# A change to a kernel

A Trainium2 kernel in raw Bass. Each change is traced through the code before it is run; then its result is given, and at the end why.

## The inputs

From the reference program:

~~~python
kernel_name = 'mk_conv_attn_hybrid_d2_conv_nchw256_r4_436eb7'
~~~

The reference program's inputs, by name, type and shape:

~~~text
x: float32 [16, 64, 16, 16]
L0_conv_W1: float32 [64, 64]
L0_conv_b1: float32 [64]
L0_conv_Wl: float32 [9, 256, 128]
L0_conv_bl: float32 [9, 128]
L0_conv_Wr: float32 [9, 256, 128]
L0_conv_Wf: float32 [128, 256]
L0_conv_bf: float32 [256]
L0_conv_W2: float32 [64, 64]
L0_conv_b2: float32 [64]
L1_attn_W_in: float32 [64, 256]
L1_attn_b_in: float32 [256]
L1_attn_W_conv: float32 [128, 128]
L1_attn_b_conv: float32 [128]
L1_attn_A_log: float32 [128, 16]
L1_attn_W_bc: float32 [128, 32]
L1_attn_b_bc: float32 [32]
L1_attn_W_dt: float32 [128, 128]
L1_attn_b_dt: float32 [128]
L1_attn_W_out: float32 [128, 64]
L1_attn_b_out: float32 [64]
L1_ffn_Wr: float32 [64, 8]
L1_ffn_br: float32 [8]
L1_ffn_ln_g: float32 [8, 64]
L1_ffn_ln_b: float32 [8, 64]
L1_ffn_W1: float32 [8, 64, 256]
L1_ffn_b1: float32 [8, 256]
L1_ffn_W2: float32 [8, 256, 64]
L1_ffn_b2: float32 [8, 64]
~~~

## The kernel

This version passes the check below. Parts that the changes do not touch are left out, as marked.

~~~python
import concourse.bass as bass
from concourse import mybir
from contextlib import ExitStack
B, D, HW = 16, 64, 256
HALF = B // 2
G = HALF
T = 2 * HW
HID, NODES, NE = 128, 64, 9
NODE = {"A": (0, 32), "B": (32, 48), "C": (48, 64)}
EDGES = [("A", "B"), ("B", "A"), ("A", "C"), ("C", "A"), ("B", "C"), ("C", "B"), ("A", "A"), ("B", "B"), ("C", "C")]
INNER, ST = 128, 16
BLK = INNER // ST
NBLK = INNER // BLK
SLOTS = NBLK // 2
CHUNKS = 4
BY_PE = (8, 9, 10, 11, 12, 13, 14, 15)
EXP, FH = 8, 256
KC = FH // 128
PAIRS = EXP // 2
NROWS = EXP * KC + NE + 2 + 1 + 1 + 1 + PAIRS + 1 + EXP + EXP
EPS = 1e-5
R, _at = {}, 0
for _name, _n in (("b1", EXP * KC), ("bl", NE), ("b_in", 2), ("b_conv", 1), ("b_dt", 1),
                  ("b_out", 1), ("b2", PAIRS), ("cb2", 1), ("ln_g", EXP), ("ln_b", EXP)):
# ... lines 25 to 32 left out
prep1 cols_ev wmt_ev a_exp a_neg a_selx prep2 wz bz b1c wbr ffn_g ffn_h ffn_l
cen1 sq1 var1 ln1 rs1 xn1 z_mm g_mm xc sg
dtz_mm b_mm c_rep_mm sp_abs sp_exp sp_ln sp_relu cs dt u dt_out u_out dt_in0 dt_in1 dhi dlo dt_pe u_in0 u_in1 u_in2 u_in3 col0 aexp
bm scan cm ysum
yg po t1 cen2 sq2 var2 ln2 rs2 lnq rq tn xn2 xh2 xl2
lg lgb m1 dd ex s1 ms1 o1 e2 m2 s2 s2r ms2 o2 den rden num wt wn vhi vlo wtr wtc wb_mm wb
f1 gl f2 me acc fold ev fin k_fold out_sem""".split()
# ... lines 40 to 42 left out
def build(nc, x, cW1, cb1, Wl, bl, Wr, Wf, bf, cW2, cb2, W_in, b_in, W_conv, b_conv, A_log, W_bc, b_bc,
# ... lines 44 to 48 left out
    dt_dram = nc.dram_tensor("dt_scratch", (2, BLK, NBLK, T), fp32, kind="Internal").ap()
    u_dram = nc.dram_tensor("u_scratch", (2, BLK, NBLK, T), fp32, kind="Internal").ap()
    ctx = ExitStack()
    with ctx:
        def sb(name, shape, dt=fp32):
            return ctx.enter_context(nc.sbuf_tensor(name, shape, dt))
        S = {n: ctx.enter_context(nc.semaphore(n)) for n in SEMS}
        def since(eng, name, count):
            if count <= 0:
                return
            eng.wait_ge(S[name], count)
        def so_far(g, ahead):
            return min(g + ahead, G)
# ... lines 62 to 72 left out
        ident = sb("ident", [128, 128])
# ... lines 74 to 76 left out
        gsel = sb("gsel", [128, NBLK])
        mask8 = sb("mask8", [128, BLK])
        selS = sb("selS", [128, 4, 32])
        selW = sb("selW", [2 * EXP, PAIRS, 128], f32r)
        foldm = sb("foldm", [128, 64])
        rank = sb("rank", [128, 4, EXP])
        selD = sb("selD", [128, len(BY_PE), 128], f32r)
        D2 = sb("D2", [128, T], f32r)
# ... lines 85 to 97 left out
        Aneg = sb("Aneg", [128, NBLK])
        Aexp = sb("Aexp", [128, NBLK])
# ... lines 100 to 107 left out
        W2s = sb("W2s", [128, EXP, KC, D])
        b1c = sb("b1c", [128, EXP * KC])
# ... lines 110 to 112 left out
        xc = sb("xc", [128, 2, T])
        sg = sb("sg", [128, 3, T])
        sp = sb("sp", [128, T])
        rl = sb("rl", [128, T])
        u = rl
        dts = sb("dts", [128, 2, T])
        Cs = sb("Cs", [128, 2, T])
        av = sb("av", [128, NBLK, T])
        ub = sb("ub", [128, NBLK, T])
        RING = 8
        hs = sb("hs", [128, RING, 2, T])
        ygs = sb("ygs", [128, T])
# ... lines 125 to 129 left out
        xnt2 = sb("xnt2", [64, T])
        X2 = sb("X2", [128, T], f32r)
        rt = sb("rt", [128, 12, 4, EXP])
        rv = sb("rv", [128, 8, 4])
        vv = sb("vv", [128, 2, 2, 2, EXP])
        wT = sb("wT", [2 * EXP, T], f32r)
        wbs = sb("wbs", [128, EXP, HW])
        hb = sb("hb", [128, 4, T])
        mes = sb("mes", [128, 2, T])
        acc = sb("accs", [128, T])
        folded = sb("folded", [128, HW])
        def within(buf, at, shape):
# ... lines 142 to 145 left out
            view = buf[:, at:at + n]
            if len(shape) > 1:
                view = view.rearrange("p (" + " ".join(names) + ") -> p " + " ".join(names), **dict(zip(names[1:], shape[1:])))
            return view, at + n
# ... lines 150 to 155 left out
        W1r = hb[:, :, :].rearrange("p r t -> p (r t)").rearrange("p (e f) -> p e f", e=EXP)
        Wrs_raw, at = within(buf0, 0, [NE, 2, HID])
        Wls, at = within(buf0, at, [NE, 2, HID])
        hT, at = within(buf0, at, [2, B, NODES])
        Wrsum, at = within(buf1, 0, [3, 2, HID])
        rT, at = within(buf1, at, [B, NODES])
        selWf, at = within(buf1[0:2 * EXP], at, [PAIRS, 2, 64])
        Wfs, at = within(buf1, at, [HW])
        bfs, at = within(buf1, at, [HW])
        Wcv, at = within(buf1, at, [INNER])
        Asel, at = within(buf1, at, [ST, BLK])
        cb1s, at = within(buf1, at, [NODES])
        cW1bd, at = within(buf1, at, [2 * NODES])
        rows, at = within(buf1[0:NROWS], at, [128])
        assert at <= NBLK * T
        P = ctx.enter_context(nc.psum_tensor("P", [128, 8, 512], fp32))
        BB = 2
        XD, XA, XB, XC, YS = 3, 4, 5, 6, 7
        v = nc.vector
        a_ = nc.scalar
        pe = nc.tensor
# ... lines 177 to 182 stand in the diff
            return [i for i, (_, d) in enumerate(EDGES) if d == t]
        xv = x.rearrange("(h b) d l w -> h d b (l w)", h=2)
        ov = out.rearrange("(h b) d l w -> h d b (l w)", h=2)
        block = ctx.enter_context(nc.Block())
        def step_out(eng, g, p):
            eng.wait_ge(S["dt"], g + 1)
            eng.dma_start(dt_dram[p].rearrange("e j t -> j e t"), dts[:, p, :]).then_inc(S["dt_out"], 16)
            eng.wait_ge(S["u"], g + 1)
            eng.dma_start(u_dram[p].rearrange("e j t -> j e t"), u[:, :]).then_inc(S["u_out"], 16)
        def loads(c, g):
            return 16 * (g if c == 0 else g + 1)
        def sp_out(sp_, g, p):
            sp_.wait_ge(S["fin"], g + 1)
            for h in range(2):
                sp_.dma_start(ov[h, :, g:g + 1, :], t1[64 * h:64 * h + 64, p:p + 1, :]).then_inc(S["out_sem"], 16)
# ... lines 198 to 218 left out
        def _(sp_):
# ... lines 220 to 242 left out
            for k in range(2):
                sp_.dma_start(rows[R["b2"]:R["b2"] + PAIRS, 64 * k:64 * k + 64], b2.rearrange("(j k) d -> k j d", k=2)[k]).then_inc(S["ld_rows"], 16)
# ... lines 245 to 275 left out
        def pool_slot(eng, g, p, n):
# ... lines 277 to 279 left out
            at = (SLOTS * g + n) % RING
            gp.tensor_tensor(hs[:, at, :, :], hs[:, at, :, :],
                             rep(Cs[:, p, :], 1, 2), ALU.mult).then_inc(S["cm"], 1)
        def pool_acc(eng, g, j):
            eng.wait_ge(S["me"], PAIRS * g + j + 1)
# ... lines 285 to 287 left out
            else:
                eng.wait_ge(S["acc"], 3 * g + j - 1)
                prev = acc[:, :]
            gp.tensor_tensor(acc[:, :], prev, mes[:, j % 2, :], ALU.add).then_inc(S["acc"], 1)
        def pool_out(eng, g):
            eng.wait_ge(S["ev"], g + 1)
            eng.wait_ge(S["cen2"], g + 1)
            gp.tensor_tensor(t1[:, g % 2, :], t1[:, g % 2, :], folded[:, :], ALU.add).then_inc(S["fin"], 1)
# ... lines 296 to 298 left out
        def pool_x2(eng, g):
# ... lines 300 to 302 left out
            since(eng, "acc", 3 * g)
            gp.tensor_tensor(X2[64:128, :], xnt2[:, :], X2[0:64, :], ALU.subtract).then_inc(S["xl2"], 1)
        def pool_router(eng, g):
            eng.wait_ge(S["xl2"], g + 1)
            eng.wait_ge(S["o2"], g + 1)
# ... lines 308 to 315 left out
            since(eng, "wtr", 4 * g)
            gp.tensor_copy(vv[:, :, :, 0, :].bitcast(f32r), w4).then_inc(S["vhi"], 1)
            eng.wait_ge(S["vhi"], g + 1)
            gp.tensor_tensor(vv[:, :, :, 1, :], w4, vv[:, :, :, 0, :], ALU.subtract).then_inc(S["vlo"], 1)
        @block.gpsimd
        def _(eng):
            gp.memset(cW1bd[:, :], 0.0).then_inc(S["k_cw1"], 1)
            gp.memset(ident[:, :], 0.0).then_inc(S["k_zero"], 1)
# ... lines 324 to 336 left out
            gp.affine_select(out=ident[:, :], in_=ident[:, :], compare_op=ALU.not_equal, fill=1.0, base=0,
# ... lines 338 to 341 left out
            gp.affine_select(out=gsel[:, :], in_=gsel[:, :], compare_op=ALU.is_ge, fill=0.0, base=0,
                             pattern=[[-BLK, NBLK]], channel_multiplier=1).then_inc(S["k_sel"], 1)
            gp.affine_select(out=selWf[:, :, :, :], in_=selWf[:, :, :, :], compare_op=ALU.not_equal, fill=1.0, base=0,
                             pattern=[[-2, PAIRS], [-1, 2], [0, 64]], channel_multiplier=1).then_inc(S["k_sel"], 1)
# ... lines 346 to 348 left out
            gp.affine_select(out=gsel[:, :], in_=gsel[:, :], compare_op=ALU.is_ge, fill=0.0, base=BLK - 1,
                             pattern=[[BLK, NBLK]], channel_multiplier=-1).then_inc(S["k_sel"], 1)
            gp.affine_select(out=selWf[:, :, :, :], in_=selWf[:, :, :, :], compare_op=ALU.not_equal, fill=1.0, base=-EXP,
                             pattern=[[-2, PAIRS], [-1, 2], [0, 64]], channel_multiplier=1).then_inc(S["k_sel"], 1)
# ... lines 353 to 358 left out
            gp.tensor_tensor(cen_m[:, :], ident[:, :], avg_m[:, :], ALU.subtract).then_inc(S["k_misc"], 1)
            gp.tensor_tensor(foldm[:, :], ident[:, 0:64], ident[:, 64:128], ALU.add).then_inc(S["k_fold"], 1)
            for k, m in enumerate(BY_PE):
                gp.tensor_tensor(selD[:, k, :].rearrange("p (s e) -> p s e", e=BLK), rep(ident[:, BLK * k:BLK * k + BLK], 1, ST),
                                 rep(ident[:, BLK * m:BLK * m + BLK], 1, ST), ALU.add).then_inc(S["k_seld"], 1)
            for m in range(4):
                gp.tensor_copy(sel0[:, m, :].rearrange("p (s e) -> p s e", e=BLK),
                               rep(ident[:, BLK * m:BLK * m + BLK], 1, ST)).then_inc(S["k_sel0"], 1)
            eng.wait_ge(S["ld_wr"], 32)
            for ti, t in enumerate("ABC"):
                e0, e1, e2 = node_edges(t)
# ... lines 370 to 385 left out
            def body(i, p, nxt, nxt2, prev):
                q = 1 - p
                def weighted(j):
                    if prev is not None:
                        pool_acc(eng, prev, j)
                if i == 0:
                    eng.wait_ge(S["dlo"], 1)
                pool_slot(eng, i, p, 0)
                if i == 0:
                    pool_restart(eng, 0, 1)
                if nxt is not None:
                    step_input(eng, gp, nxt, q)
                pool_slot(eng, i, p, 1)
                if prev is not None:
                    pool_x2(eng, prev)
                    pool_router(eng, prev)
                pool_slot(eng, i, p, 2)
                if prev:
# ... lines 404 to 428 stand in the diff
            pool_out(eng, G - 2)
            for j in (1, 2):
                pool_acc(eng, G - 1, j)
        def act_lnA1(eng, g, bank=XD):
            eng.wait_ge(S["cen1"], g + 1)
            since(eng, "var1", g)
            a_.activation(sq[:, :], P[:, bank, 0:HW], ACT.Square).then_inc(S["sq1"], 1)
        def act_lnA2(eng, g, bank=XD):
            eng.wait_ge(S["var1"], g + 1)
            since(eng, "xn1", g)
            a_.activation(rs[:, :], P[:, bank, HW:T], ACT.Ln, bias=epst[:, 0:1]).then_inc(S["ln1"], 1)
            eng.wait_ge(S["ln1"], g + 1)
            a_.activation(rs[:, :], rs[:, :], ACT.Exp, scale=-0.5).then_inc(S["rs1"], 1)
        def act_siluz(eng, g):
            eng.wait_ge(S["z_mm"], g + 1)
# ... lines 444 to 446 left out
            a_.activation(xc[:, g % 2, :], P[:, XA, :], ACT.Silu, bias=bz[:, 0:1]).then_inc(S["xc"], 1)
        def act_silug(eng, g):
            eng.wait_ge(S["g_mm"], g + 1)
            since(eng, "yg", g - 2)
            a_.activation(sg[:, g % 3, :], P[:, gbank(g), :], ACT.Silu, bias=cols[:, R["b_in"] + 1:R["b_in"] + 2]).then_inc(S["sg"], 1)
        def act_abs(eng, g):
            eng.wait_ge(S["dtz_mm"], g + 1)
            since(eng, "dt", g)
            a_.activation(sp[:, :], P[:, XA, :], ACT.Abs, bias=cols[:, R["b_dt"]:R["b_dt"] + 1]).then_inc(S["sp_abs"], 1)
        def act_softplus(eng, g):
            eng.wait_ge(S["sp_abs"], g + 1)
            a_.activation(sp[:, :], sp[:, :], ACT.Exp, scale=-1.0).then_inc(S["sp_exp"], 1)
            eng.wait_ge(S["sp_exp"], g + 1)
            a_.activation(sp[:, :], sp[:, :], ACT.Ln, bias=onet[:, 0:1]).then_inc(S["sp_ln"], 1)
        def act_c(eng, g, p, bank=XC):
            eng.wait_ge(S["c_rep_mm"], g + 1)
            since(eng, "cm", SLOTS * (g - 1))
            a_.activation(Cs[:, p, :], P[:, bank, :], ACT.Identity, bias=bbcol[:, 1:2]).then_inc(S["cs"], 1)
        def act_dhi(eng, g):
            eng.wait_ge(S["dt"], g + 1)
            since(eng, "dt_pe", len(BY_PE) * g)
            a_.activation(D2[64:128, :], dts[64:128, g % 2, :], ACT.Copy).then_inc(S["dhi"], 1)
        def act_decay(eng, g, *blocks):
            for m in blocks:
                steps = av[:, m, :].rearrange("p (h f) -> p h f", h=2)[:, :, 1:HW]
                if m in BY_PE:
                    eng.wait_ge(S["dt_pe"], len(BY_PE) * g + BY_PE.index(m) + 1)
                    since(eng, "scan", SLOTS * (g - 1) + m // 2 + 1)
                    dt_of = P[:, (YS, XA)[m % 2], :].rearrange("p (h f) -> p h f", h=2)[:, :, 1:HW]
                elif g == 0 and m < 4:
                    eng.wait_ge(S["pdt"], m + 1)
                    dt_of = P[:, (YS, XB)[m % 2], :].rearrange("p (h f) -> p h f", h=2)[:, :, 1:HW]
# ... lines 479 to 482 left out
                a_.activation(steps, dt_of, ACT.Exp, scale=Aneg[:, m:m + 1]).then_inc(S["aexp"], 1)
        def act_lnF1(eng, g):
            eng.wait_ge(S["cen2"], g + 1)
            since(eng, "var2", g)
            a_.activation(sq2[:, :], P[:, XB, 0:HW], ACT.Square).then_inc(S["sq2"], 1)
        def act_rs2(eng, g):
            a_.activation(rs2[:, :], P[:, XB, HW:T], ACT.Ln, bias=epst[:, 0:1]).then_inc(S["ln2"], 1)
        def act_rq(eng, g):
            a_.activation(rqs[:, :], P[:, XB, HW:T], ACT.Ln, scale=1.0 + EPS, bias=eps2t[:, 0:1]).then_inc(S["lnq"], 1)
        def act_rs2_exp(eng, g):
            eng.wait_ge(S["ln2"], g + 1)
            a_.activation(rs2[:, :], rs2[:, :], ACT.Exp, scale=-0.5).then_inc(S["rs2"], 1)
        def act_rq_exp(eng, g):
            eng.wait_ge(S["lnq"], g + 1)
            a_.activation(rqs[:, :], rqs[:, :], ACT.Exp, scale=-0.5).then_inc(S["rq"], 1)
        def act_lnF2(eng, g):
            eng.wait_ge(S["var2"], g + 1)
            since(eng, "tn", g)
            since(eng, "xn2", 2 * g)
            since(eng, "xh2", 2 * g)
            if g < G - 1:
                act_rs2(eng, g)
                act_rq(eng, g)
                act_rs2_exp(eng, g)
                act_rq_exp(eng, g)
            else:
                act_rq(eng, g)
                act_rs2(eng, g)
                act_rq_exp(eng, g)
                act_rs2_exp(eng, g)
        def act_router(eng, g):
            eng.wait_ge(S["dd"], g + 1)
            a_.activation(chances, rt[:, 1], ACT.Exp).then_inc(S["ex"], 1)
# ... lines 516 to 522 stand in the diff
                since(eng, "me", PAIRS * g)
# ... lines 524 to 536 stand in the diff
                                 (Wins[64:128, :], W_in, "ld_wssm"), (Wbcs[:, :], W_bc, "ld_wssm"), (Wdts[:, :], W_dt, "ld_wssm"),
                                 *((Wouts[32 * q:32 * q + 32, :], W_out.rearrange("(c q e) n -> q c e n", c=4, q=4)[q], "ld_wssm") for q in range(4))):
                eng.dma_start(ap, src).then_inc(S[sem], 16)
            a_.preload_act_table_set("natural_log_exp_and_others")
            eng.wait_ge(S["k_misc"], 4)
            eng.wait_ge(S["gn_var"], 1)
            a_.activation(gvar[:, :], P[:, 0, 2 * HALF:3 * HALF], ACT.Ln, bias=epst[:, 0:1]).then_inc(S["gn_ln"], 1)
            eng.wait_ge(S["gn_ln"], 1)
            a_.activation(grs[:, :], gvar[:, :], ACT.Exp, scale=-0.5).then_inc(S["gn_rs"], 1)
            eng.wait_ge(S["prep1"], 4)
            eng.wait_ge(S["wmt_ev"], 2)
            a_.activation(Aexp[:, :], P[:, 7, 192:192 + NBLK], ACT.Exp).then_inc(S["a_exp"], 1)
            eng.wait_ge(S["r_add"], 3)
            for b in (0, HALF // 2):
                part = rT[:, :, :].rearrange("p (h b) n -> p h b n", h=2)[:, :, b:b + HALF // 2, :]
                a_.activation(part, part, ACT.Relu, scale=1.0 / 3.0).then_inc(S["r_ready"], 1)
            eng.wait_ge(S["ffn_g"], 1)
            a_.activation(W1H[:, :, :], W1g[:, :, :], ACT.Copy).then_inc(S["ffn_h"], 1)
            def body(i, p, nxt, nxt2, prev):
# ... lines 556 to 564 left out
                    act_lnF2(eng, prev)
                if nxt is not None:
                    act_c(eng, nxt, q)
                act_decay(eng, i, 11)
                if nxt2 is not None:
                    act_lnA1(eng, nxt2)
                act_decay(eng, i, 12, 13)
                if prev is not None:
                    act_router(eng, prev)
                if nxt2 is not None:
                    act_lnA2(eng, nxt2)
                act_decay(eng, i, 14, 15)
                if prev is None:
                    act_dhi(eng, nxt)
                if prev is not None:
# ... lines 580 to 593 stand in the diff
                    act_silug(eng, nxt2)
                a_.preload_act_table_set("natural_log_exp_and_others")
                if nxt is not None:
                    act_decay(eng, nxt, 0, 1)
                if nxt2 is not None:
                    act_abs(eng, nxt2)
                    act_softplus(eng, nxt2)
                if nxt is not None:
                    act_decay(eng, nxt, 2, 3)
            act_lnA1(eng, 0, XA)
            act_lnA2(eng, 0, XA)
            a_.preload_act_table_set("silu_and_others")
            act_siluz(eng, 0)
            a_.preload_act_table_set("natural_log_exp_and_others")
            act_abs(eng, 0)
            act_softplus(eng, 0)
            eng.wait_ge(S["b_mm"], 1)
            a_.activation(B0, P[:, BB, :], ACT.Identity, bias=bbcol[:, 0:1]).then_inc(S["b0"], 1)
            act_lnA1(eng, 1)
            act_decay(eng, 0, 0, 1)
            act_c(eng, 0, 0, XA)
            act_lnA2(eng, 1)
            act_decay(eng, 0, 2, 3)
            act_dhi(eng, 0)
            a_.preload_act_table_set("silu_and_others")
            act_siluz(eng, 1)
            act_silug(eng, 0)
            act_silug(eng, 1)
            a_.preload_act_table_set("natural_log_exp_and_others")
            act_decay(eng, 0, 4, 5)
            act_abs(eng, 1)
            act_softplus(eng, 1)
            for i in range(G):
                body(i, i % 2, i + 1 if i + 1 < G else None, i + 2 if i + 2 < G else None, i - 1 if i > 0 else None)
            act_lnF1(eng, G - 1)
            act_lnF2(eng, G - 1)
            act_router(eng, G - 1)
# ... lines 631 to 638 stand in the diff
                    act_wb(eng, G - 1, n - 2)
        ring = P[:, 0:2, :]
        MIXED = (XA, XB, 0, 1)
        def dve_slot(eng, g, n):
            c = n // 2
            if n == 0:
                eng.wait_ge(S["b_mm"], g + 1)
            if g == 0 and n < 2:
                eng.wait_ge(S["pu"], 2 * n + 2)
                eng.wait_ge(S["b0"], 1)
                v.tensor_tensor(ring, ring, rep(B0, 1, 2), ALU.mult).then_inc(S["bm"], 1)
            else:
                if n % 2 == 0:
                    eng.wait_ge(S[f"u_in{c}"], loads(c, g))
                since(eng, "scan", SLOTS * g + n)
# ... lines 654 to 656 left out
            eng.wait_ge(S["aexp"], NBLK * g + 2 * n + 2)
# ... lines 658 to 662 left out
        def dve_xn(eng, g, bank=XD):
            eng.wait_ge(S["rs1"], g + 1)
            since(eng, "g_mm", g)
            v.tensor_tensor(xnt[:, :], P[:, bank, 0:HW], rs[:, :], ALU.mult).then_inc(S["xn1"], 1)
        def dve_relu(eng, g):
# ... lines 668 to 672 left out
            v.tensor_scalar(rl[:, :], P[:, XA, :], bdt, 0.0, ALU.add, ALU.max).then_inc(S["sp_relu"], 1)
        def dve_gate(eng, g):
# ... lines 675 to 677 left out
            v.tensor_tensor(ygs[:, :], P[:, YS, :], sg[:, g % 3, :], ALU.mult).then_inc(S["yg"], 1)
        def dve_t1(eng, g, p):
            eng.wait_ge(S["po"], g + 1)
            since(eng, "out_sem", 32 * (g - 1))
            v.scalar_tensor_tensor(out=t1[:, p, :], in0=P[:, XC, 0:HW], scalar=cols[:, R["b_out"]:R["b_out"] + 1],
                                   in1=res[:, slice(g * HW, g * HW + HW)], op0=ALU.add, op1=ALU.add).then_inc(S["t1"], 1)
        def dve_lnF(eng, g):
            eng.wait_ge(S["rs2"], g + 1)
            since(eng, "lg", 2 * g)
            v.tensor_tensor(tns[:, :], P[:, XB, 0:HW], rs2[:, :], ALU.mult).then_inc(S["tn"], 1)
        def dve_xn2(eng, g, between=None):
            eng.wait_ge(S["rq"], g + 1)
            since(eng, "xl2", g)
            for h in range(2):
                q = slice(64 * h, 64 * h + 64)
                v.tensor_tensor(xnt2[:, HW * h:HW * h + HW], P[q, XB, 0:HW], rqs[q, :], ALU.mult).then_inc(S["xn2"], 1)
            if between is not None:
                between()
            since(eng, "f1", EXP * KC * g)
            for h in range(2):
# ... lines 698 to 700 left out
                v.tensor_tensor(X2[0:64, HW * h:HW * h + HW], P[q, XB, 0:HW], rqs[q, :], ALU.mult).then_inc(S["xh2"], 1)
        def dve_router1(eng, g):
            logits = P[:, XC, 0:4 * EXP].rearrange("p (c e) -> p c e", e=EXP)
# ... lines 704 to 706 left out
            since(eng, "ex", g)
            v.tensor_tensor(rt[:, 1], logits, rep(rv[:, 0], 2, EXP), ALU.subtract).then_inc(S["dd"], 1)
        def dve_router2(eng, g, norm=None):
            bc = lambda k: rep(rv[:, k], 2, EXP)
            ranked = P[:, XC, 128:128 + 4 * EXP].rearrange("p (c e) -> p c e", e=EXP)
            eng.wait_ge(S["ex"], g + 1)
# ... lines 713 to 717 left out
            v.tensor_tensor(rt[:, 4], ranked, bc(1), ALU.is_equal).then_inc(S["o1"], 1)
            eng.wait_ge(S["o1"], g + 1)
            v.scalar_tensor_tensor(out=rt[:, 5], in0=rt[:, 4], scalar=-2.0, in1=chances, op0=ALU.mult, op1=ALU.add).then_inc(S["e2"], 1)
            eng.wait_ge(S["e2"], g + 1)
# ... lines 722 to 734 left out
            v.tensor_tensor(rt[:, 8], rt[:, 7], bc(3), ALU.is_equal).then_inc(S["o2"], 1)
        def dve_expert(eng, g, j):
            eng.wait_ge(S["f2"], EXP * KC * g + 2 * KC * (j + 1))
            eng.wait_ge(S["wb"], PAIRS * g + j + 1)
            since(eng, "acc", 3 * g + (j >= 2))
            v.scalar_tensor_tensor(out=mes[:, j % 2, :], in0=P[:, (XC, XD)[j % 2], :], scalar=cols[:, R["b2"] + j:R["b2"] + j + 1],
                                   in1=rows_w[:, j, :], op0=ALU.add, op1=ALU.mult).then_inc(S["me"], 1)
        @block.vector
        def _(eng):
# ... lines 744 to 764 left out
            v.tensor_reduce(mask8[:, :], ident[:, :].rearrange("p (j e) -> p e j", e=BLK), AX, ALU.add).then_inc(S["k_mask"], 1)
# ... lines 766 to 794 left out
            for ti, t in enumerate("ABC"):
                e0, e1, e2 = (R["bl"] + i for i in node_edges(t))
                v.tensor_tensor(blsum[:, ti:ti + 1], cols[:, e0:e0 + 1], cols[:, e1:e1 + 1], ALU.add).then_inc(S["bls_ready"], 1)
            eng.wait_ge(S["bls_ready"], 3)
            for ti, t in enumerate("ABC"):
                e2 = R["bl"] + node_edges(t)[2]
                v.tensor_tensor(blsum[:, ti:ti + 1], blsum[:, ti:ti + 1], cols[:, e2:e2 + 1], ALU.add).then_inc(S["bls_ready"], 1)
# ... lines 802 to 819 left out
            for ti, t in enumerate("ABC"):
                lo, hi = NODE[t]
                n = hi - lo
                bank, at = ((4, 0), (5, 0), (5, B * n))[ti]
                v.tensor_tensor(rT[:, :, lo:hi], P[:, bank, at:at + B * n].rearrange("p (b n) -> p b n", n=n),
# ... lines 825 to 844 left out
            dve_xn(eng, 0, XA)
# ... lines 846 to 851 left out
            def body(i, p, nxt, nxt2, prev):
                q = 1 - p
                def experts(j):
                    if prev is not None:
                        dve_expert(eng, prev, j)
# ... lines 857 to 859 left out
                if prev is not None:
                    dve_gate(eng, prev)
                if i > 0 and nxt is not None:
                    dve_relu(eng, nxt)
                if prev is not None:
                    dve_t1(eng, prev, q)
                dve_slot(eng, i, 1)
                if prev is not None:
                    dve_lnF(eng, prev)
                    dve_xn2(eng, prev)
                    dve_router2(eng, prev, nxt2)
                dve_slot(eng, i, 2)
                if i == 0:
                    dve_relu(eng, 1)
                if i == 0:
# ... lines 875 to 895 stand in the diff
            dve_t1(eng, G - 1, 1)
            dve_xn2(eng, G - 1, lambda: dve_lnF(eng, G - 1))
            eng.wait_ge(S["xh2"], 2 * G)
            v.tensor_tensor(X2[64:128, :], xnt2[:, :], X2[0:64, :], ALU.subtract).then_inc(S["xl2"], 1)
            dve_router1(eng, G - 1)
            dve_router2(eng, G - 1)
            for j in range(PAIRS):
                dve_expert(eng, G - 1, j)
            eng.wait_ge(S["fold"], G)
            eng.wait_ge(S["fin"], G - 1)
            v.tensor_tensor(t1[:, (G - 1) % 2, :], P[:, YS, 0:HW], t1[:, (G - 1) % 2, :], ALU.add).then_inc(S["fin"], 1)
        def pe_sum(eng, g, k):
            eng.wait_ge(S["cm"], SLOTS * g + 2 * k + 2)
            if k == 0:
                since(eng, "yg", g)
                eng.wait_ge(S["aexp"], NBLK * g + 15)
                since(eng, "wb", PAIRS * min(g, G - 1))
            for q in range(4):
                n = 2 * k + q // 2
                last = pe.matmul(P[32 * q:32 * q + 32, YS, :], selS[:, k, :], hs[:, (SLOTS * g + n) % RING, q % 2, :],
                                 start=(k == 0), stop=(k == 3))
            last.then_inc(S["ysum"], 1)
        def pe_cenA(eng, g, bank=XD):
            since(eng, "me", PAIRS * (g - 3))
            pe.matmul(P[:, bank, 0:HW], cen_m[:, :], res[:, slice(g * HW, g * HW + HW)], start=True, stop=True).then_inc(S["cen1"], 1)
        def pe_varA(eng, g, bank=XD):
            eng.wait_ge(S["sq1"], g + 1)
            pe.matmul(P[:, bank, HW:T], avg_m[:, :], sq[:, :], start=True, stop=True).then_inc(S["var1"], 1)
        def pe_projz(eng, g):
            eng.wait_ge(S["xn1"], g + 1)
# ... lines 926 to 928 left out
            since(eng, "aexp", NBLK * (g - 1))
            since(eng, "gl", EXP * KC * (g - 2) - 1)
            for h in range(2):
                last = pe.matmul(P[:, XA, HW * h:HW * h + HW], Wzs[:, h, :], xnt[:, :], start=True, stop=True)
            last.then_inc(S["z_mm"], 1)
        def pe_projg(eng, g):
# ... lines 935 to 937 left out
            since(eng, "gl", EXP * KC * (g - 2))
            for h in range(2):
                last = pe.matmul(P[:, gbank(g), HW * h:HW * h + HW], Wgs[:, h, :], xnt[:, :], start=True, stop=True)
            last.then_inc(S["g_mm"], 1)
        def pe_dtz(eng, g):
            eng.wait_ge(S["xc"], g + 1)
            pe.matmul(P[:, XA, :], Wdts[:, :], xc[:, g % 2, :], start=True, stop=True).then_inc(S["dtz_mm"], 1)
# ... lines 945 to 948 left out
        def pe_c(eng, g, bank=XC):
            if bank == XC:
# ... lines 951 to 954 left out
            pe.matmul(P[:, bank, :], Wrep[:, 1].rearrange("p s e -> p (s e)"), xc[:, g % 2, :], start=True, stop=True).then_inc(S["c_rep_mm"], 1)
        def pe_po(eng, g):
            eng.wait_ge(S["yg"], g + 1)
            since(eng, "me", PAIRS * g)
            eng.wait_ge(S["sg"], so_far(g, 3))
            for h in range(2):
                last = pe.matmul(P[64 * h:64 * h + 64, XC, 0:HW], Wouts[:, :], ygs[:, HW * h:HW * h + HW], start=True, stop=True)
            last.then_inc(S["po"], 1)
        def pe_cenF(eng, g, p):
            eng.wait_ge(S["t1"], g + 1)
            since(eng, "gl", EXP * KC * g)
            pe.matmul(P[:, XB, 0:HW], cen_m[:, :], t1[:, p, :], start=True, stop=True).then_inc(S["cen2"], 1)
        def pe_varF(eng, g):
            eng.wait_ge(S["sq2"], g + 1)
            pe.matmul(P[:, XB, HW:T], avg_m[:, :], sq2[:, :], start=True, stop=True).then_inc(S["var2"], 1)
        def pe_spread(eng, g, m):
# ... lines 971 to 973 left out
            elif m == 9:
                eng.wait_ge(S["sp_relu"], so_far(g, 2))
            else:
                eng.wait_ge(S["aexp"], NBLK * g + m - 1)
            pe.matmul(P[:, (YS, XA)[m % 2], :], selD[:, m - BY_PE[0], :], D2[:, :],
                      start=True, stop=True).then_inc(S["dt_pe"], 1)
        def pe_dt0(eng, m):
            if m >= 2:
                eng.wait_ge(S["aexp"], m - 1)
            pe.matmul(P[:, (YS, XB)[m % 2], :], sel0[:, m, :], dts[:, 0, :], start=True, stop=True).then_inc(S["pdt"], 1)
        def pe_u0(eng, m):
            pe.matmul(P[:, m % 2, :], sel0[:, m, :], u[:, :], start=True, stop=True).then_inc(S["pu"], 1)
        def pe_router(eng, g):
            eng.wait_ge(S["cs"], so_far(g, 3))
            pe.matmul(P[:, XC, 0:4 * EXP], ident[:, :], rep(brs[:, :], 1, 4), start=True, stop=False).then_inc(S["lgb"], 1)
            eng.wait_ge(S["tn"], g + 1)
            for q in range(2):
                pe.matmul(P[:, XC, 2 * EXP * q:2 * EXP * q + 2 * EXP], tns[:, 128 * q:128 * q + 128],
# ... lines 992 to 1014 stand in the diff
            eng.wait_ge(S["wb"], PAIRS * (g + 1))
            for h in range(2):
                pe.matmul(P[64 * h:64 * h + 64, YS, 0:HW], foldm[:, :], acc[:, HW * h:HW * h + HW], start=True, stop=False)
            eng.wait_ge(S["me"], PAIRS * (g + 1))
            for h in range(2):
                last = pe.matmul(P[64 * h:64 * h + 64, YS, 0:HW], foldm[:, :], mes[:, 1, HW * h:HW * h + HW], start=False, stop=True)
# ... lines 1021 to 1033 stand in the diff
            e, k = r // KC, r % KC
# ... lines 1035 to 1043 stand in the diff
            pe.matmul(P[at:at + 64, (XC, XD)[pair % 2], :], W2s[:, e, k, :], hb[:, r % 4, :],
                      start=(k == 0), stop=(k == KC - 1)).then_inc(S["f2"], 1)
        def pe_pair(eng, g, p):
            if p < EXP:
                pe_f1(eng, g, 2 * p)
                pe_f1(eng, g, 2 * p + 1)
# ... lines 1050 to 1055 stand in the diff
        @block.tensor
        def _(eng):
            eng.wait_ge(S["k_sel"], 6)
            eng.wait_ge(S["gn_agg"], HALF)
            pe.matmul(P[:, 0, 0:HALF], pair_m[:, :], mv[:, :, 0], start=True, stop=True).then_inc(S["gn_avg"], 1)
            eng.wait_ge(S["gn_dsq"], 2)
            pe.matmul(P[:, 0, 2 * HALF:3 * HALF], pair_m[:, :], gdev[:, 1, :], start=True, stop=True).then_inc(S["gn_var"], 1)
            eng.wait_ge(S["ld_wgn"], 48)
            eng.wait_ge(S["gn_ln"], 1)
            def features(fh):
                for b in range(HALF):
                    if fh == 0:
                        eng.wait_ge(S["gn_out"], b + 1)
                    last = pe.matmul(P[:, 2 * fh + b // 4, 128 * (b % 4):128 * (b % 4) + 128], gn[:, b, 128 * fh:128 * fh + 128],
                                     cW1bd[:, :], start=True, stop=True)
                    if b % 4 == 3:
                        last.then_inc(S["ht_mm"], 1)
# ... lines 1073 to 1076 left out
            pe.transpose(P[:, 7, 0:NROWS], rows[:, :], ident[0:NROWS, 0:NROWS]).then_inc(S["prep1"], 1)
            eng.wait_ge(S["ld_wssm"], 160)
            pe.transpose(P[:, 7, 128:192], Wins[0:64, 0:128], ident[0:64, 0:64]).then_inc(S["prep1"], 1)
            eng.wait_ge(S["a_selx"], 1)
            pe.matmul(P[:, 7, 192:192 + NBLK], Asel[:, :, :].rearrange("p s e -> p (s e)"), gsel[:, :], start=True, stop=True).then_inc(S["prep1"], 1)
            eng.wait_ge(S["bbx"], 1)
            pe.transpose(P[:, 7, 208:210], bbx[:, :, :].rearrange("p s e -> p (s e)"), ident[0:2, 0:2]).then_inc(S["prep1"], 1)
            eng.wait_ge(S["wrs_ready"], 6)
            eng.wait_ge(S["ht_ev"], 4)
            for ti, t in enumerate("ABC"):
                lo, hi = NODE[t]
                n = hi - lo
                bank, at = ((4, 0), (5, 0), (5, B * n))[ti]
                for fh in range(2):
                    last = pe.matmul(P[:, bank, at:at + B * n], Wrsum[:, ti, fh, :], hT[:, fh, :, lo:hi], start=(fh == 0), stop=(fh == 1))
                last.then_inc(S["o_mm"], 1)
# ... lines 1093 to 1098 left out
            for ti, t in enumerate("ABC"):
                todo = [(i, fh) for i in node_edges(t) for fh in range(2)]
                for n, (i, fh) in enumerate(todo):
                    last = pe.matmul(P[:, 6, B * ti:B * ti + B], Wls[:, i, fh, :], mu[:, "ABC".index(EDGES[i][0]), fh, :],
                                     start=(n == 0), stop=(n == len(todo) - 1))
                last.then_inc(S["c_mm"], 1)
            eng.wait_ge(S["ld_wf"], 64)
            def outputs(c):
                eng.wait_ge(S["r_ready"], c // 2 + 1)
                for b in range(2 * c, 2 * c + 2):
                    for h in range(2):
                        last = pe.matmul(P[64 * h:64 * h + 64, c, HW * (b % 2):HW * (b % 2) + HW], rT[:, HALF * h + b, :], Wfs[:, :],
                                         start=True, stop=True)
                last.then_inc(S["out_mm"], 1)
# ... lines 1113 to 1125 left out
            pe_cenA(eng, 0, XA)
            pe_varA(eng, 0, XA)
# ... lines 1128 to 1146 left out
            pe_c(eng, 0, XA)
# ... lines 1148 to 1156 left out
            eng.wait_ge(S["aexp"], 4)
            eng.wait_ge(S["ld_ffn"], 32)
            for e in range(EXP):
                for k in range(KC):
                    last = pe.matmul(P[:, XB, KC * e + k:KC * e + k + 1], W1r[0:64, e, 128 * k:128 * k + 128],
                                     cols[0:64, R["ln_b"] + e:R["ln_b"] + e + 1], start=True, stop=True)
            last.then_inc(S["prep2"], 1)
            eng.wait_ge(S["k_selu"], 4)
            eng.wait_ge(S["k_seld"], len(BY_PE))
            def body(i, p, nxt, nxt2, prev):
# ... lines 1167 to 1174 left out
                if prev is not None:
                    eng.wait_ge(S["xn1"], so_far(prev, 3))
                    since(eng, "me", PAIRS * prev)
                    pe_warm(eng, 2, XD)
                    pe_varF(eng, prev)
                pe_spread(eng, i, 11)
                if nxt is not None:
                    pe_c(eng, nxt)
                pe_spread(eng, i, 12)
                if nxt2 is not None:
                    pe_cenA(eng, nxt2)
                if prev is not None:
                    pe_router(eng, prev)
                pe_spread(eng, i, 13)
                if nxt2 is not None:
                    pe_varA(eng, nxt2)
# ... lines 1191 to 1211 stand in the diff
                if prev is not None:
                    pe_pair(eng, prev, 8)
                if nxt is not None:
                    pe_b(eng, nxt)
                if nxt2 is not None:
                    pe_dtz(eng, nxt2)
                for k in range(4):
                    if k == 3 and nxt is None:
                        pe_warm(eng, 10, XB)
                    pe_sum(eng, i, k)
            for i in range(G):
                if i == 1:
                    eng.wait_ge(S["k_selw"], 1)
                    eng.wait_ge(S["k_fold"], 1)
                    eng.wait_ge(S["ld_dup"], 64)
                    eng.wait_ge(S["ffn_l"], 1)
                    eng.wait_ge(S["b1c"], 1)
                body(i, i % 2, i + 1 if i + 1 < G else None, i + 2 if i + 2 < G else None, i - 1 if i > 0 else None)
            pe_po(eng, G - 1)
            pe_warm(eng, 2)
            pe_cenF(eng, G - 1, 1)
            pe_warm(eng, 4)
            pe_varF(eng, G - 1)
# ... lines 1235 to 1252 stand in the diff
        ('L1_attn_W_in', 'W_in'), ('L1_attn_b_in', 'b_in'), ('L1_attn_W_conv', 'W_conv'), ('L1_attn_b_conv', 'b_conv'),
        ('L1_attn_A_log', 'A_log'), ('L1_attn_W_bc', 'W_bc'), ('L1_attn_b_bc', 'b_bc'), ('L1_attn_W_dt', 'W_dt'),
        ('L1_attn_b_dt', 'b_dt'), ('L1_attn_W_out', 'W_out'), ('L1_attn_b_out', 'b_out'), ('L1_ffn_Wr', 'fWr'),
        ('L1_ffn_br', 'fbr'), ('L1_ffn_ln_g', 'ln_g'), ('L1_ffn_ln_b', 'ln_b'), ('L1_ffn_W1', 'W1'), ('L1_ffn_b1', 'b1'),
        ('L1_ffn_W2', 'W2'), ('L1_ffn_b2', 'b2')]
def kernel(**inputs):
    import numpy as _np
    import concourse.bacc as _bacc
    from concourse import mybir as _mybir
    from concourse.bass_utils import run_bass_kernel_spmd as _run
    nc = _bacc.Bacc("TRN2", target_bir_lowering=False, num_devices=1)
    arrays, args = {}, {}
    for name, short in _INS:
        a = _np.ascontiguousarray(inputs[name])
        arrays[f"in_{name}"] = a
# ... lines 1268 to 1272 left out
~~~

## The check

Each version is built for the chip and then run in the instruction-level simulator with its race detector on. The run must end, and the outputs must be finite and agree with the reference within bounds. A version can fail by a data race, a semaphore race, a deadlock, NaN or inf, wrong values, a read of memory that it has not written, or a refusal by the build. The simulator fills memory that was never written with NaN and refuses most reads of bytes that still belong to an earlier tile. The race detector takes semaphore waits and drains, with what follows from them, as order. Queue order serves between TensorE's matmuls and transposes, except in the row-tile case below; on another engine it does not order a compute instruction's write after an earlier compute instruction's read, whatever the distance. It also counts as data races, when nothing orders them, two engines on one PSUM bank and 32-partition quadrant, reads included; two matmuls from different row tiles of one tiling mode into one bank and quadrant; and two Pool instructions in which different Q7 cores both read or both write the same 16 partitions, the cores being counted from each operand's start partition. A wait on an engine's compute instruction covers its earlier compute instructions. Most reads of SBUF or PSUM bytes last written under another tensor's name are refused, padding included.

## Change 1, to the kernel above

~~~diff
--- before.py
+++ after.py
@@ -177,6 +177,8 @@
         gp = nc.gpsimd
         rows_w = wbs[:, :, :].rearrange("p (j k) f -> p j (k f)", k=2)
         chances = P[:, XC, 64:64 + 4 * EXP].rearrange("p (c e) -> p c e", e=EXP)
+        def f1_bank(r):
+            return (XB, YS, XD, XA, XB, XD)[r] if r < 6 else (XA, XB)[r % 2]
         def gbank(g):
             return XC if g < 2 else XB
         def node_edges(t):
@@ -404,25 +406,25 @@
                     pool_out(eng, prev - 1)
                 pool_slot(eng, i, p, 3)
                 pool_slot(eng, i, p, 4)
+                weighted(1)
                 pool_slot(eng, i, p, 5)
-                weighted(1)
+                weighted(2)
                 if nxt is not None:
                     eng.wait_ge(S["cm"], SLOTS * i + 6)
                     if prev is not None:
-                        eng.wait_ge(S["acc"], 3 * prev + 1)
+                        eng.wait_ge(S["acc"], 3 * prev + 2)
                     pool_dlo(eng, nxt)
                     eng.wait_ge(S["dlo"], nxt + 1)
                 pool_slot(eng, i, p, 6)
                 if nxt is not None and i > 0:
                     pool_restart(eng, nxt, 0)
                     pool_restart(eng, nxt, 1)
-                weighted(2)
+                weighted(3)
                 if nxt is not None:
                     pool_slot(eng, i, p, 7)
                 if nxt is not None and i == 0:
                     pool_restart(eng, nxt, 0)
                     pool_restart(eng, nxt, 1)
-                weighted(3)
             for i in range(G):
                 body(i, i % 2, i + 1 if i + 1 < G else None, i + 2 if i + 2 < G else None, i - 1 if i > 0 else None)
             pool_router(eng, G - 1)
@@ -516,7 +518,7 @@
         def act_wt(eng, g):
             eng.wait_ge(S["wtr"], 4 * (g + 1))
             since(eng, "wb_mm", PAIRS * g)
-            a_.activation(wT[:, :], P[0:2 * EXP, XD, :], ACT.Copy).then_inc(S["wtc"], 1)
+            a_.activation(wT[:, :], P[0:2 * EXP, YS, :], ACT.Copy).then_inc(S["wtc"], 1)
         def act_wb(eng, g, r):
             eng.wait_ge(S["wb_mm"], PAIRS * g + r + 1)
             if r == 0:
@@ -524,13 +526,16 @@
             a_.activation(rows_w[:, r, :], P[:, YS, :], ACT.Copy).then_inc(S["wb"], 1)
         def act_folded(eng, g):
             eng.wait_ge(S["fold"], g + 1)
+            eng.wait_ge(S["o2"], g + 2)
             since(eng, "fin", g)
-            a_.activation(folded[:, :], P[:, YS, 0:HW], ACT.Copy).then_inc(S["ev"], 1)
+            a_.activation(folded[:, :], P[:, XC, HW:T], ACT.Copy).then_inc(S["ev"], 1)
         def act_gelu(eng, g, p):
             for r in (2 * p, 2 * p + 1):
+                if r == 1 and g > 0:
+                    act_folded(eng, g - 1)
                 eng.wait_ge(S["f1"], EXP * KC * g + r + 1)
                 since(eng, "f2", EXP * KC * g + max(r - 3, 0))
-                a_.activation(hb[:, r % 4, :], P[:, (XA, XB)[r % 2], :], ACT.Gelu, bias=b1c[:, r:r + 1]).then_inc(S["gl"], 1)
+                a_.activation(hb[:, r % 4, :], P[:, f1_bank(r), :], ACT.Gelu, bias=b1c[:, r:r + 1]).then_inc(S["gl"], 1)
         @block.scalar
         def _(eng):
             for ap, src, sem in ((Wcv[:, :], W_conv, "ld_wssm"), (Als[:, :], A_log, "ld_wssm"), (Wins[0:64, :], W_in, "ld_wssm"),
@@ -580,14 +585,12 @@
                     a_.preload_act_table_set("gelu_and_others")
                     for n in range(EXP):
                         act_gelu(eng, prev, n)
-                        if n == 0 and nxt is not None:
-                            act_dhi(eng, nxt)
-                        if n == 0 and prev > 0:
-                            act_folded(eng, prev - 1)
                         if n == 1:
                             act_wt(eng, prev)
                         if n in range(2, 6):
                             act_wb(eng, prev, n - 2)
+                        if n == 6 and nxt is not None:
+                            act_dhi(eng, nxt)
                 if nxt2 is not None:
                     a_.preload_act_table_set("silu_and_others")
                     act_siluz(eng, nxt2)
@@ -631,8 +634,6 @@
             a_.preload_act_table_set("gelu_and_others")
             for n in range(EXP):
                 act_gelu(eng, G - 1, n)
-                if n == 0:
-                    act_folded(eng, G - 2)
                 if n == 1:
                     act_wt(eng, G - 1)
                 if n in range(2, 6):
@@ -875,21 +876,21 @@
                     eng.wait_ge(S["prep2"], 3)
                     v.tensor_tensor(b1c[:, :], P[:, XB, 0:EXP * KC], cols[:, R["b1"]:R["b1"] + EXP * KC], ALU.add).then_inc(S["b1c"], 1)
                 dve_slot(eng, i, 3)
+                experts(0)
                 dve_slot(eng, i, 4)
-                experts(0)
+                experts(1)
                 dve_slot(eng, i, 5)
+                experts(2)
                 if i == 0:
                     dve_xn(eng, 2)
-                experts(1)
                 dve_slot(eng, i, 6)
-                experts(2)
+                experts(3)
                 dve_slot(eng, i, 7)
                 if nxt is None:
                     last = hs[:, (SLOTS * G - 1) % RING, :, :]
                     eng.wait_ge(S["cm"], SLOTS * G - 1)
                     eng.wait_ge(S["scan"], SLOTS * G)
                     v.tensor_tensor(last, last, rep(Cs[:, p, :], 1, 2), ALU.mult).then_inc(S["cm"], 1)
-                experts(3)
             for i in range(G):
                 body(i, i % 2, i + 1 if i + 1 < G else None, i + 2 if i + 2 < G else None, i - 1 if i > 0 else None)
             dve_gate(eng, G - 1)
@@ -992,23 +993,22 @@
                           Wrt[:, :, :].rearrange("p h e -> p (h e)"), start=False, stop=(q == 1)).then_inc(S["lg"], 1)
         def pe_wt(eng, g):
             eng.wait_ge(S["vlo"], g + 1)
-            eng.wait_ge(S["xn1"], so_far(g, 4))
-            since(eng, "me", PAIRS * g)
+            eng.wait_ge(S["gl"], EXP * KC * g + 2)
             for h in range(2):
                 for q in range(2):
                     at = HW * h + 128 * q
-                    pe.transpose(P[0:2 * EXP, XD, at:at + 128], vv[:, q, h].rearrange("p r e -> p (r e)"), ident[:, :]).then_inc(S["wtr"], 1)
+                    pe.transpose(P[0:2 * EXP, YS, at:at + 128], vv[:, q, h].rearrange("p r e -> p (r e)"), ident[:, :]).then_inc(S["wtr"], 1)
         def pe_wb(eng, g, r):
             if r == 0:
                 eng.wait_ge(S["wtc"], g + 1)
-                since(eng, "ev", g)
             else:
                 eng.wait_ge(S["wb"], PAIRS * g + r)
             pe.matmul(P[:, YS, :], selW[:, r, :], wT[:, :], start=True, stop=True).then_inc(S["wb_mm"], 1)
         def pe_fold(eng, g):
             eng.wait_ge(S["acc"], 3 * g + 3)
-            for h in range(2):
-                last = pe.matmul(P[64 * h:64 * h + 64, YS, 0:HW], foldm[:, :], acc[:, HW * h:HW * h + HW], start=True, stop=True)
+            eng.wait_ge(S["ex"], g + 2)
+            for h in range(2):
+                last = pe.matmul(P[64 * h:64 * h + 64, XC, HW:T], foldm[:, :], acc[:, HW * h:HW * h + HW], start=True, stop=True)
             last.then_inc(S["fold"], 1)
         def pe_fold_last(eng, g):
             eng.wait_ge(S["acc"], 3 * g + 2)
@@ -1021,13 +1021,20 @@
             last.then_inc(S["fold"], 1)
         def pe_f1(eng, g, r):
             e, k = r // KC, r % KC
+            done = EXP * KC * g
             if r == 0:
                 eng.wait_ge(S["xl2"], g + 1)
+            if r == 1:
+                eng.wait_ge(S["aexp"], NBLK * so_far(g, 2) - 1)
+            if r == 2:
+                eng.wait_ge(S["xn1"], so_far(g, 4))
+                since(eng, "me", PAIRS * g)
+            if r == 3:
                 eng.wait_ge(S["sp_relu"], so_far(g, 2))
                 eng.wait_ge(S["aexp"], NBLK * so_far(g, 2))
-            if r >= 2:
-                eng.wait_ge(S["gl"], EXP * KC * g + r - 1)
-            bank = (XA, XB)[r % 2]
+            if r >= 4:
+                eng.wait_ge(S["gl"], done + (1, 3, 4, 5)[r - 4] if r < 8 else done + r - 1)
+            bank = f1_bank(r)
             pe.matmul(P[:, bank, :], W1H[:, e, 128 * k:128 * k + 128], X2[:, :], start=True, stop=False)
             pe.matmul(P[:, bank, :], W1L[:, e, 128 * k:128 * k + 128], X2[:, :], start=False, stop=True).then_inc(S["f1"], 1)
         def pe_f2(eng, g, r):
@@ -1035,9 +1042,10 @@
             eng.wait_ge(S["gl"], EXP * KC * g + r + 1)
             pair = r // (2 * KC)
             if r == 0:
-                eng.wait_ge(S["e2"], g + 1)
+                eng.wait_ge(S["o2"], g + 1)
+                since(eng, "ev", g)
             if r == 2 * KC:
-                eng.wait_ge(S["wtc"], g + 1)
+                eng.wait_ge(S["gl"], EXP * KC * g + 6)
             if r % (2 * KC) == 0 and pair >= 2:
                 eng.wait_ge(S["me"], PAIRS * g + pair - 1)
             at = 64 * (e % 2)
@@ -1050,6 +1058,28 @@
             if p > 0:
                 pe_f2(eng, g, 2 * p - 2)
                 pe_f2(eng, g, 2 * p - 1)
+        def pe_experts(eng, g):
+            for r in range(4):
+                pe_f1(eng, g, r)
+            if g > 0:
+                pe_fold(eng, g - 1)
+            pe_f1(eng, g, 4)
+            pe_f2(eng, g, 0)
+            pe_wt(eng, g)
+            pe_f2(eng, g, 1)
+            pe_f1(eng, g, 5)
+            pe_f2(eng, g, 2)
+            pe_f1(eng, g, 6)
+            pe_wb(eng, g, 0)
+            pe_f2(eng, g, 3)
+            pe_f1(eng, g, 7)
+            pe_f2(eng, g, 4)
+            pe_f2(eng, g, 5)
+            pe_wb(eng, g, 1)
+            for n in range(4, 8):
+                pe_pair(eng, g, n)
+                if n < 6:
+                    pe_wb(eng, g, n - 2)
         def pe_warm(eng, n, bank=YS):
             for _ in range(n):
                 pe.matmul(P[:, bank, :], W1H[:, 0, 0:128], W1H[:, 0:2, :].rearrange("p e f -> p (e f)"), start=True, stop=True)
@@ -1191,21 +1221,7 @@
                 pe_spread(eng, i, 14)
                 pe_spread(eng, i, 15)
                 if prev is not None:
-                    eng.wait_ge(S["xl2"], prev + 1)
-                    pe_warm(eng, 2, XB)
-                    pe_pair(eng, prev, 0)
-                    if prev > 0:
-                        pe_fold(eng, prev - 1)
-                    pe_f1(eng, prev, 2)
-                    pe_f1(eng, prev, 3)
-                    pe_wt(eng, prev)
-                    pe_f2(eng, prev, 0)
-                    pe_f2(eng, prev, 1)
-                    for n in range(2, 6):
-                        pe_pair(eng, prev, n)
-                        pe_wb(eng, prev, n - 2)
-                    for n in range(6, 8):
-                        pe_pair(eng, prev, n)
+                    pe_experts(eng, prev)
                 if nxt2 is not None:
                     pe_projz(eng, nxt2)
                     pe_projg(eng, nxt2)
@@ -1235,18 +1251,8 @@
             pe_warm(eng, 6)
             pe_router(eng, G - 1)
             pe_warm(eng, 3)
-            pe_pair(eng, G - 1, 0)
-            pe_fold(eng, G - 2)
-            pe_f1(eng, G - 1, 2)
-            pe_f1(eng, G - 1, 3)
-            pe_wt(eng, G - 1)
-            pe_f2(eng, G - 1, 0)
-            pe_f2(eng, G - 1, 1)
-            for n in range(2, 6):
-                pe_pair(eng, G - 1, n)
-                pe_wb(eng, G - 1, n - 2)
-            for n in range(6, 9):
-                pe_pair(eng, G - 1, n)
+            pe_experts(eng, G - 1)
+            pe_pair(eng, G - 1, 8)
             pe_fold_last(eng, G - 1)
 _INS = [('x', 'x'), ('L0_conv_W1', 'cW1'), ('L0_conv_b1', 'cb1'), ('L0_conv_Wl', 'Wl'), ('L0_conv_bl', 'bl'),
         ('L0_conv_Wr', 'Wr'), ('L0_conv_Wf', 'Wf'), ('L0_conv_bf', 'bf'), ('L0_conv_W2', 'cW2'), ('L0_conv_b2', 'cb2'),
~~~

### Trace

1. The hunks in order:
- `f1_bank(r)`: r 0 to 5 use XB, YS, XD, XA, XB, XD; later r alternate XA and XB.
- Pool body: `weighted(1..3)` move one slot earlier; the `acc` wait before `pool_dlo` becomes 3*prev+2.
- `act_wt` reads YS instead of XD. `act_folded` gains an `o2` wait and reads XC columns 256:512. It now sits between gelu r=0 and r=1. Gelu reads `f1_bank(r)`.
- ACT body and tail: `act_dhi` moves to n == 6; the old `act_folded` calls are removed.
- DVE body: `experts(0..3)` move earlier.
- PE: `pe_wt` writes YS after `gl`; `pe_wb` loses its `ev` wait; `pe_fold` writes XC 256:512 after `ex`. `pe_f1` and `pe_f2` get new waits, and `pe_experts` replaces the two inline sequences.

2. Is each `pe_f1` bank free when it is written? Take g=1, so i=2 and done=16.
- r=0, XB: `xl2`>=2. `pe_router` has waited `tn`, and the xl2 chain follows the XB reads.
- r=1, YS: `aexp`>=47. Block 14 of group 2 makes the count 32+15=47, which is the last spread reader of YS.
- r=2, XD: `xn1`>=5 and `me`>=4, so the LN tenant and the earlier pair 3 have been read.
- r=3, XA: `aexp`>=48, block 15 of group 2.
- r=4 reuses XB after gl 17 (gelu 0). r=5 reuses XD after gl 19 (gelu 2). r=6 reuses XA after gl 20 (gelu 3). r=7 reuses XB after gl 21 (gelu 4).
- r=8 waits gl 23, which is gelu 6, the previous XA reader. Later r keep r-1.
The bank rotation closes on these counts. For g=7, `so_far` clamps at 8; YS is free because `pe_po` waits `yg`.

3. YS after r=1: `pe_wt` waits `gl` done+2, so gelu 1 has read it. `pe_wb(0)` waits `wtc`, so `act_wt` has read it. Each later `pe_wb(r)` waits `wb` 4g+r. The next `pe_sum` waits all the `wb` it needs. The removed `ev` wait protected the fold in YS, which now lives in XC for every group but the last. The last fold waits `wb` 4(g+1) in `pe_fold_last`. This closes.

4. Can the new PE and ACT orders block each other? At g=1 PE issues f1 0 to 3, fold(0), f1 4, f2 0, wt, f2 1, f1 5, f2 2, f1 6, wb 0, f2 3, f1 7, f2 4, f2 5, wb 1. ACT runs gelu 0, folded(0), gelu 1 to 3, wt, gelu 4, 5, wb 0, gelu 6, 7, wb 1.
- `act_folded(0)` needs fold 1, which PE issues after f1 3 and before any wait on gelu 1.
- f2 0 needs `ev` 1 from `act_folded(0)`.
- wt needs gelu 1, and ACT's wt comes after gelu 3, whose f1 is already issued.
- wb 0 needs only `wtc`. gelu 6 needs f2 up to index 2, gelu 7 up to index 3; both are issued.
No cycle shows here.

5. Does `act_dhi` at n == 6 block Pool or DVE? gelu 12 and 13 need f2 counts 9 and 10 of the group. f2 8 needs `me` 4g+1, from `experts(0)` after slot 3. `experts(0)` and `experts(1)` need `acc` 3g, complete from the group before. Pool's `weighted(1)` then gives acc 3g+1, which `experts(2)` needs; `weighted(2)` gives 3g+2, which the new wait before `pool_dlo` needs. The dhi producer does not depend on slot 6. `experts(3)` before slot 7 needs f2 16, from `pe_pair(prev, 8)`, which comes after the projections and before `pe_sum`. `projg` needs gelu 15, which needs f2 count 12, issued earlier. No cycle appears in the printed lines; lines 277-279, 285-287 and 935-937 are left out.

6. XD for pair 1: f2 r=4 waits `gl` done+6, so gelu 5 has read XD. XC for pair 0: f2 r=0 waits `o2` g+1 and `ev` g, so both the router reads and `act_folded` are over. These close.

7. `pe_fold` now writes `P[64 * h:64 * h + 64, XC, HW:T]`, all 128 partitions of bank XC. Who else uses XC at that time? Router2 of the following group reads it after `eng.wait_ge(S["ex"], g + 1)`:
`v.tensor_tensor(rt[:, 4], ranked, bc(1), ALU.is_equal)` with `ranked = P[:, XC, 128:...]`, and the e2 instruction, whose `in1=chances` is `P[:, XC, 64:...]`. Both are VectorE PSUM reads of bank XC in all four quadrants. The columns are disjoint from 256:512, but the Trainium skill's PSUM page states that collisions go by bank and quadrant, not by address.

8. What orders `pe_fold(g-1)` against o1 and e2 of group g? Its own waits are `acc` 3g, which is a Pool count from the previous body, and `ex` g+1. `ex` is exactly what releases router2, so it orders the fold after the exponentials and not after o1 or e2. The `o2` waits in `act_folded` and f2 r=0 come later than the fold and cannot cover it.

9. Could an earlier PE wait cover e2? `xl2` covers xh2, which precedes router2 on DVE. `sp_relu` comes from before, and `aexp` counts ACT instructions, whose waits do not reach e2. The candidate is `xn1` in f1 r=2: `dve_router2(eng, prev, nxt2)` passes the norm, and the place of `dve_xn` is in left-out lines. If it stands after e2, then for g=1..4 the wait `xn1`>=g+4 names a later DVE instruction and covers o1 and e2. So the early groups cannot be decided from the printed code.

10. The late groups can be decided. At g=5, i=6 and nxt2 is None, so no norm is passed. `so_far(5, 4)` is 8, and xn1 8 was reached in body 5 with nxt2=7. The wait in f1 r=2 is therefore met long before router2(5). The same holds at g=6.

11. At g=7 in the tail, DVE runs `dve_router1(eng, G - 1)` and `dve_router2(eng, G - 1)` without a norm. PE runs f1 0 to 3, then `pe_fold(6)`: `acc`>=21 and `ex`>=8. After ex 8, DVE reads XC for o1 and e2 while PE may write XC. No DVE wait names `fold` before those reads. Nothing orders the pair in either direction.

12. Weighing. The rotation, the YS reuse and the expert order close on printed counts. The fold into XC is unordered with VectorE's reads of the same bank and quadrants, certainly at g=5, 6 and 7, and perhaps earlier depending on the left-out place of the norm. It needs no wrong value to be reported, since the race detector counts two engines on one bank and quadrant. No deadlock was found that would come first. The forecast is a data race on PSUM bank XC between the fold matmul and the router2 reads.

Verdict before the run: it fails with a data race (chance of passing: 8 in 100).

### Result

The version failed with a data race.

~~~text
PsumBankConflict: PSUM bank conflict (core 0): PE WRITE(P) and the earlier DVE READ(P) both use PSUM bank 6, partitions 0-31, and nothing orders them: the earlier instruction is DVE instruction #333 and engine PE is only synchronized with DVE instructions through #329.
Prior Instruction I-2807 : DVE TensorScalarPtr wait:S[o1]>=6 out=[dt.float32@rt_set+160:[[384, 128], [1, 32]]] in=[dt.float32@rt_set+128:[[384, 128], [1, 32]], -2, dt.float32@P_set+3136:[[4096, 128], [1, 32]]] op0=AluOpType.mult reverse0=False op1=AluOpType.add reverse1=False apply_transpose=False is_tensor_scalar_addr=False is_scalar_tensor_tensor=True is_tensor_tensor_scan=False negate_second_output=False  update:S[e2]++1
Current Instruction I-4316 :  PE Matmult wait:S[ex]>=6 out=[dt.float32@P_set+3328:[[4096, 64], [1, 256]]] in=[dt.float32@accs_set:[[512, 128], [1, 256]], dt.float32@foldm_set:[[64, 128], [1, 64]]] start_tensor_calc=True stop_tensor_calc=True tile_size=(128, 64) tile_position=(0, 0) 
~~~

## Trying a fix

Steps 7, 8 and 10 found it: bank 6 is XC, PE I-4316 is `pe_fold(4)`, released by `ex`>=6, and DVE I-2807 (#333) is group 5's e2; PE knows DVE only through #329. The fold must wait for `o2`, router2's end, which covers o1 and e2.

~~~diff
--- before.py
+++ after.py
@@ -1007,5 +1007,5 @@
         def pe_fold(eng, g):
             eng.wait_ge(S["acc"], 3 * g + 3)
-            eng.wait_ge(S["ex"], g + 2)
+            eng.wait_ge(S["o2"], g + 2)
             for h in range(2):
                 last = pe.matmul(P[64 * h:64 * h + 64, XC, HW:T], foldm[:, :], acc[:, HW * h:HW * h + HW], start=True, stop=True)
~~~

`o2` is router2's last printed DVE instruction, so its wait covers every earlier read of XC there, for all groups. The new risk is a cycle: PE now stops before f1 4. Yet `act_folded` and f2 0 already demand the same `o2` count, and router2 printed needs only `ex`, which ACT gives before gelu 0. A second fault in the regrouped banks, hidden by the first, weighs more than a deadlock. Chance of passing: 80 in 100.

The patched version passed the check.

The run confirms the simulator's order for the patched version, which was not run on a chip. The patch cures the fault and keeps every part of the change. It gives up the overlap of the fold and f1 4 with router2 after `ex`. Waiting for `e2` would cover the printed reads, but lines 722 to 734 are left out. The `o2` wait in `act_folded` is now redundant through `fold`. No other printed place needs mending.

## Why change 1 failed

The deciding rule is in the check and, for the chip, on the Trainium skill's PSUM page: two engines on one bank and quadrant collide even at disjoint columns. Before the change the fold stood in YS, and pair 0's write to XC was held by `eng.wait_ge(S["e2"], g + 1)`. If the two overlap in time, a chip raises `PSUM_COLLISION`, and the reader mostly gets wrong data.

The trace in hindsight. Steps 7 and 8 decided it. Step 9 left groups 1 to 4 open because the place of the norm is in left-out lines. The first report fell in group 5, the first of the groups that step 10 decided, so the `xn1` wait likely covered the earlier groups. The failing run ended there, so it did not test groups 6 and 7. The orders that steps 4 and 5 examined are borne out by the patched version, which keeps them and runs to the end.

To carry over. When a matmul's output moves into a PSUM bank and quadrant that another engine also uses, check that waits order the matmul against each of that engine's accesses there. For reads that come first, the waits ahead of the matmul must reach, directly or through other waits, a compute instruction or a drain of the reading engine at or after the last read. A wait that merely releases that reader, or one placed on the later evacuation, does not protect it, even at disjoint columns.
